# A change to a kernel

A Trainium2 kernel in Tile for eight cores. Each change is traced through the code before it is run; then its result is given, and at the end why.

## The inputs

From the reference program:

~~~python
kernel_name = 'mk_decoder_postln_d1_seqx_r4_33bc7c'
~~~

The reference program's inputs, by name, type and shape, before any split over the cores:

~~~text
x: bfloat16 [16, 256, 256]
ctx_2048: bfloat16 [16, 77, 512]
L0_attn_Wqkv: bfloat16 [256, 768]
L0_attn_Wproj: bfloat16 [256, 256]
L0_attn_bproj: bfloat16 [256]
L0_xattn_w_qkv: bfloat16 [768, 256]
L0_xattn_w_proj: bfloat16 [256, 256]
L0_xattn_b_proj: bfloat16 [256]
L0_ffn_router_w: bfloat16 [8, 256]
L0_ffn_router_b: bfloat16 [8]
L0_ffn_gate_w: bfloat16 [8, 1024, 256]
L0_ffn_up_w: bfloat16 [8, 1024, 256]
L0_ffn_down_w: bfloat16 [8, 256, 1024]
~~~

## The kernel

This version passes the check below.

~~~python
import contextlib
import concourse.bass as bass
import concourse.tile as tile
from concourse import mybir
from concourse.libnrt import PhysicalAddress, get_dma_mask_from_physical, logical_to_physical_core_id
FP32 = mybir.dt.float32
BF16 = mybir.dt.bfloat16
U32 = mybir.dt.uint32
AF = mybir.ActivationFunctionType
ALU = mybir.AluOpType
AX = mybir.AxisListType
B = 2
N = 256
C = 256
H = 16
D = 16
NC = 77
T = 4
E = 8
F = 1024
CAP = 96
MAIN = 64
REM = 32
EPS = 1e-5
NEG = -1e30
RC_MIN, RC_MAX = 1e-25, 1e25
GROUPS = [list(range(8))]
def input_shard_spec():
    all8 = ("core_a", "core_b", "hbm")
    return {
        "x": (all8, None, None),
        "ctx_2048": (all8, None, None),
        "L0_ffn_gate_w": (all8, None, None),
        "L0_ffn_up_w": (all8, None, None),
        "L0_ffn_down_w": (all8, None, None),
    }
def first_bits(mask, n):
    out = 0
    for _ in range(n):
        low = mask & -mask
        assert low, "too few engines"
        out |= low
        mask ^= low
    return out
def bc(ap, pos, n):
    v = ap.unsqueeze(pos)
    shape = list(v.shape)
    shape[pos] = n
    return v.to_broadcast(shape)
def kernel(tc, ins, outs):
    nc = tc.nc
    ins = {k: v[tuple(slice(None) for _ in v.shape)] for k, v in ins.items()}
    x, ctx = ins["x"], ins["ctx_2048"]
    out = outs[0][:, :, :]
    wqkv, wproj, bproj = ins["L0_attn_Wqkv"], ins["L0_attn_Wproj"], ins["L0_attn_bproj"]
    wqkv2, wproj2, bproj2 = ins["L0_xattn_w_qkv"], ins["L0_xattn_w_proj"], ins["L0_xattn_b_proj"]
    rw, rb = ins["L0_ffn_router_w"], ins["L0_ffn_router_b"]
    gw, uw, dw = ins["L0_ffn_gate_w"], ins["L0_ffn_up_w"], ins["L0_ffn_down_w"]
    with contextlib.ExitStack() as ctxs, tc.sbuf_pool(name="sb", bufs=1) as sb, tc.psum_pool(name="ps", bufs=1) as ps, \
         tc.manual_schedule(engines={mybir.EngineType.PE, mybir.EngineType.Activation}):
        def tl(name, shape, dt=BF16, tag=None, bufs=1):
            return sb.tile(shape, dt, name=name, tag=tag or name, bufs=bufs)
        def bank(tag, shape, dt=FP32):
            return ps.tile(shape, dt, name=tag, tag=tag, bufs={"sc": 2, "av": 2, "m": 2}[tag])
        queue = []
        now = [0]
        def later(n, fn):
            queue.append((now[0] + n, len(queue), fn))
        def tick():
            now[0] += 1
            while True:
                due = [q for q in queue if q[0] <= now[0]]
                if not due:
                    return
                q = min(due, key=lambda q: q[:2])
                queue.remove(q)
                q[2]()
        def flush():
            while queue:
                tick()
        X_sb = tl("X_sb", [128, B, 2, C])
        x_sb = [X_sb[:, b] for b in range(B)]
        w_qkv = tl("w_qkv", [128, 2, 768])
        nc.sync.dma_start(x_sb[0], x[0].rearrange("(u p) c -> p u c", p=128))
        nc.scalar.dma_start(w_qkv[:], wqkv.rearrange("(k p) c -> p k c", p=128))
        nc.sync.dma_start(x_sb[1], x[1].rearrange("(u p) c -> p u c", p=128))
        raw = tl("raw", [128, 6144])
        gw_n = raw[:, 0:2048].rearrange("p (k c) -> p k c", c=C)
        uw_n = raw[:, 2048:4096].rearrange("p (k c) -> p k c", c=C)
        dw_n = raw[:, 4096:6144].rearrange("p (k c) -> p k c", c=F)
        nc.sync.dma_start(gw_n, gw.rearrange("e (k p) c -> p (e k) c", p=128))
        nc.scalar.dma_start(uw_n, uw.rearrange("e (k p) c -> p (e k) c", p=128))
        nc.sync.dma_start(dw_n, dw.rearrange("e (k p) c -> p (e k) c", p=128))
        w_proj = tl("w_proj", [128, 2, C])
        nc.scalar.dma_start(w_proj[:], wproj.rearrange("(k p) c -> p k c", p=128))
        bp_bc = tl("bp_bc", [128, C])
        nc.sync.dma_start(bp_bc[:], bproj.partition_broadcast(128))
        w2_n = tl("w2_n", [128, 6, C])
        nc.sync.dma_start(w2_n[:], wqkv2.rearrange("(k p) c -> p k c", p=128))
        ctx_sb = tl("ctx_sb", [NC, B, 512])
        nc.sync.dma_start(ctx_sb[:], ctx.rearrange("b m c -> m b c"))
        wp2_n = tl("wp2_n", [128, 2, C])
        nc.sync.dma_start(wp2_n[:], wproj2.rearrange("(k p) c -> p k c", p=128))
        bp2_bc = tl("bp2_bc", [128, C])
        nc.sync.dma_start(bp2_bc[:], bproj2.partition_broadcast(128))
        rw_n = tl("rw_n", [E, C])
        nc.sync.dma_start(rw_n[:], rw)
        rb_n = tl("rb_n", [1, E])
        nc.sync.dma_start(rb_n[:], rb.unsqueeze(0))
        ones = tl("ones", [128, 128])
        nc.vector.memset(ones[:], 1.0)
        warm = bank("av", [128, 512])
        for _ in range(44):
            nc.tensor.matmul(warm[:, 0:64], ones[:], ones[:, 0:64], start=True, stop=True)
        ident = tl("ident", [128, 128])
        nc.gpsimd.affine_select(out=ident[:], in_=ones[:], pattern=[[-1, 128]], compare_op=ALU.is_equal,
                                fill=0.0, base=0, channel_multiplier=1)
        hmask = tl("hmask", [128, 8, 64])
        nc.gpsimd.memset(hmask[:], 1.0)
        nc.gpsimd.affine_select(out=hmask[:], in_=hmask[:], pattern=[[-16, 8], [0, 64]], compare_op=ALU.is_ge,
                                fill=0.0, base=0, channel_multiplier=1)
        nc.gpsimd.affine_select(out=hmask[:], in_=hmask[:], pattern=[[16, 8], [0, 64]], compare_op=ALU.is_ge,
                                fill=0.0, base=15, channel_multiplier=-1)
        neghalf = tl("neghalf", [128, 1], FP32)
        nc.gpsimd.memset(neghalf[:], -0.5)
        KS = [0, 56, 120, 176]
        band = tl("band", [80, 4, 64])
        nc.gpsimd.memset(band[:], 1.0)
        for j in range(4):
            off = KS[j] - 64 * j
            nc.gpsimd.affine_select(out=band[:, j, :], in_=band[:, j, :], pattern=[[1, 64]], compare_op=ALU.is_ge,
                                    fill=0.0, base=8 - off, channel_multiplier=-1)
            nc.gpsimd.affine_select(out=band[:, j, :], in_=band[:, j, :], pattern=[[-1, 64]], compare_op=ALU.is_ge,
                                    fill=0.0, base=8 + off, channel_multiplier=1)
        v1 = [tl(f"v1{b}", [128, 4, H, 17]) for b in range(B)]
        warm_act = tl("warm_act", [128, 1], FP32)
        V2 = tl("V2", [128, B, 2, H, 17])
        v2 = [V2[:, b] for b in range(B)]
        ve = tl("ve", [NC, B, H, 17])
        for t_ in (v1[0][:], v1[1][:], v2[0], v2[1], ve[:]):
            nc.gpsimd.memset(t_.rearrange("p a h e -> p (a h) e")[:, :, 16:17], 1.0)
        upper = tl("upper", [128, 128])
        nc.gpsimd.affine_select(out=upper[:], in_=ones[:], pattern=[[1, 128]], compare_op=ALU.is_gt,
                                fill=0.0, base=0, channel_multiplier=-1)
        iota_e = tl("iota_e", [128, E], FP32)
        nc.gpsimd.iota(iota_e[:], pattern=[[1, E]], base=0, channel_multiplier=0, allow_small_or_imprecise_dtypes=True)
        iota_s = tl("iota_s", [128, CAP])
        nc.gpsimd.iota(iota_s[:], pattern=[[1, CAP]], base=1, channel_multiplier=0, allow_small_or_imprecise_dtypes=True)
        X1b = tl("X1b", [128, B, 2, C], FP32)
        Xh = tl("Xh", [128, B, 2, C])
        Xl = tl("Xl", [128, B, 2, C])
        x1b, xh, xl = ([t_[:, b] for b in range(B)] for t_ in (X1b, Xh, Xl))
        w_gu = tl("w_gu", [128, E, 4096])
        early = tl("early", [128, E * 2048], tag="w_dn")
        w_mine = tl("w_mine", [128, 6144])
        w2T = tl("w2T", [128, 2, 768])
        wp2T = tl("wp2T", [128, 2, C])
        rwT = tl("rwT", [128, 2, E])
        keT = tl("keT", [128, 2, B, NC])
        def ln_stats(src):
            st = tl("st", [128, 6], FP32, bufs=4)
            nc.vector.bn_stats(st[:], src)
            mv = tl("mv", [128, 2], FP32, bufs=4)
            nc.vector.bn_aggr(mv[:], st[:])
            rs = tl("rs", [128, 1], FP32, bufs=4)
            nc.vector.tensor_scalar_add(rs[:], mv[:, 1:2], EPS)
            nc.gpsimd.tensor_tensor(rs[:], rs[:], neghalf[:], op=ALU.pow)
            return mv[:, 0:1], rs[:]
        def ln_stats2(srcs):
            st = tl("st2", [128, 2, 6], FP32)
            mv = tl("mv2", [128, 2, 2], FP32)
            rs = tl("rs2", [128, 2], FP32)
            for u in range(2):
                nc.vector.bn_stats(st[:, u, :], srcs[u])
            for u in range(2):
                nc.vector.bn_aggr(mv[:, u, :], st[:, u, :])
            nc.vector.tensor_scalar_add(rs[:], mv[:, :, 1], EPS)
            nc.gpsimd.tensor_tensor(rs[:], rs[:], neghalf[:].to_broadcast([128, 2]), op=ALU.pow)
            return [(mv[:, u, 0:1], rs[:, u:u + 1]) for u in range(2)]
        def normalise(eng, dst, src, mr):
            eng.tensor_scalar(dst, src, mr[0], mr[1], op0=ALU.subtract, op1=ALU.mult)
        def broadcast(dst, src):
            with tc.collective(replica_groups=GROUPS, shared_outs=[dst], sems=1) as cc:
                (recv,) = cc.sems
                inc = cc.remote_dma_broadcast_einops(dst, src, remote_sem=recv, repeat="R p f -> S p R f")
                cc.wait_inc(recv, inc, acquire=[dst])
        def to_rank0(cc, sem, dst, src):
            for arm in tc.SwitchCoreId([mybir.EngineType.Pool]):
                rank = arm.logical % 8
                root = logical_to_physical_core_id(arm.logical - rank, arm.node_id_4)
                pa = PhysicalAddress.from_phys(root, node_id=arm.node_id_4)
                mask = first_bits(get_dma_mask_from_physical(int(arm) % 128, root), 8)
                cc.remote_dma(dst[:, rank], src, remote_sem=sem, pid=pa.pnc, routing_id=pa.rid, dma_engine_mask=mask)
                if rank == 0:
                    cc.wait_inc(sem, 64, acquire=[dst])
        weight_tiles = {}
        def weights():
            for wi, wn in enumerate((gw_n, uw_n)):
                for k in range(2):
                    pt = bank("m", [128, 1024], BF16)
                    for f in range(8):
                        nc.tensor.transpose(pt[:, f * 128:(f + 1) * 128], wn[:, f, k * 128:(k + 1) * 128], ident[:])
                    dst = w_mine[:, wi * 2048 + k * 1024: wi * 2048 + (k + 1) * 1024]
                    (nc.scalar.copy if k else nc.vector.tensor_copy)(dst, pt[:])
                    yield
            broadcast(w_gu[:], w_mine[:, 0:4096])
            for g in range(2):
                pt = bank("m", [128, 1024], BF16)
                for f4 in range(4):
                    f = g * 4 + f4
                    for k in range(2):
                        nc.tensor.transpose(pt[:, f4 * 256 + k * 128: f4 * 256 + (k + 1) * 128],
                                            dw_n[:, k, f * 128:(f + 1) * 128], ident[:])
                dst = w_mine[:, 4096 + g * 1024: 4096 + (g + 1) * 1024]
                (nc.scalar.copy if g else nc.vector.tensor_copy)(dst, pt[:])
                yield
            w_dn = weight_tiles["dn"] = tl("w_dn", [128, E, 2048])
            broadcast(w_dn[:], w_mine[:, 4096:6144])
            yield
        def setup2():
            for b in range(B):
                nc.gpsimd.tensor_copy(ve[:, b, :, 0:16], ctx_sb[:, b, 256:512].rearrange("m (h d) -> m h d", d=16))
            for k in range(2):
                pt = bank("m", [128, 1024], BF16)
                for m in range(6):
                    nc.tensor.transpose(pt[:, m * 128:(m + 1) * 128], w2_n[:, m, k * 128:(k + 1) * 128], ident[:])
                (nc.scalar.copy if k else nc.vector.tensor_copy)(w2T[:, k, :], pt[:, 0:768])
                yield
            pt = bank("m", [128, 1024], BF16)
            for k in range(2):
                for m in range(2):
                    nc.tensor.transpose(pt[:, k * 256 + m * 128:k * 256 + (m + 1) * 128], wp2_n[:, m, k * 128:(k + 1) * 128], ident[:])
                nc.tensor.transpose(pt[:, 512 + k * 8:512 + k * 8 + 8], rw_n[:, k * 128:(k + 1) * 128], ident[0:E, 0:E])
            nc.vector.tensor_copy(wp2T[:].rearrange("p k c -> p (k c)"), pt[:, 0:512])
            nc.vector.tensor_copy(rwT[:].rearrange("p k c -> p (k c)"), pt[:, 512:528])
            yield
            pt = bank("m", [128, 1024], BF16)
            for a in range(2):
                for b in range(B):
                    o = (a * 2 + b) * 128
                    nc.tensor.transpose(pt[:, o:o + NC], ctx_sb[:, b, a * 128:(a + 1) * 128], ident[0:NC, 0:NC])
            ptv = pt[:, 0:512].rearrange("p (a b m) -> p a b m", a=2, b=2)[:, :, :, 0:NC]
            nc.vector.tensor_copy(keT[:], ptv)
            yield
        def fill(dst, n):
            for _ in range(n):
                nc.tensor.matmul(dst, ones[:], w2T[:, 0, 0:512], start=True, stop=True)
        def to_T(src, xT=None):
            xT = xT or tl("xT", [128, 2, 256], bufs=2)
            pt = bank("m", [128, 2, 2, 128], BF16)
            for k in range(2):
                for u in range(2):
                    nc.tensor.transpose(pt[:, k, u, :], src[:, u, k * 128:(k + 1) * 128], ident[:])
            nc.vector.tensor_copy(xT[:], pt[:].rearrange("p k u t -> p k (u t)"))
            return xT
        def project_q(xT, w, eng=None):
            q = tl("q", [128, 2, 256], bufs=2)
            pq = bank("m", [128, 2, 256])
            for a in range(2):
                for k in range(2):
                    nc.tensor.matmul(pq[:, a, :], w[:, k, a * 128:(a + 1) * 128], xT[:, k, :], start=k == 0, stop=k == 1)
            (eng or nc.scalar.copy)(q[:], pq[:])
            return q
        def per_head(q, b, into=None):
            qm_t = into if into is not None else tl("qm", [128, 4096]) if b == 0 else tl("qm1", [128, 6144], tag="raw")
            qm = qm_t[:, 0:4096].rearrange("p (a h q) -> p a h q", a=2, h=8)
            for a in range(2):
                nc.vector.tensor_mul(qm[:, a].rearrange("p h (r q) -> p h r q", r=4),
                                     bc(q[:, a, :].rearrange("p (r q) -> p r q", r=4), 1, 8), bc(hmask[:], 2, 4))
            return qm
        def project_k(xT, w, kT=None, eng=None):
            kT = kT or tl("kT", [128, 2, 256], bufs=2)
            pq = bank("m", [128, 2, 256])
            for a in range(2):
                for k in range(2):
                    nc.tensor.matmul(pq[:, a, :], w[:, k, 256 + a * 128:256 + (a + 1) * 128], xT[:, k, :], start=k == 0, stop=k == 1)
            (eng or nc.scalar.copy)(kT[:], pq[:])
            return kT
        rcs = tl("rcs", [128, B, 4, H], FP32)
        def recip(av, rc):
            nc.vector.reciprocal(rc, av[:, 0:H * 17].rearrange("p (h e) -> p h e", e=17)[:, :, 16])
        def attn_tail(av, rc, w, resid, done, into=None, lag=later):
            avv = av[:, 0:H * 17].rearrange("p (h e) -> p h e", e=17)
            ao = tl("ao", [128, H, 16], bufs=2)
            nc.vector.tensor_mul(ao[:], avv[:, :, 0:16], bc(rc, 2, 16))
            tail_rest(ao, w, resid, done, lag, into)
        def tail_rest(ao, w, resid, done, lag, into=None):
            def step2():
                pt = bank("m", [128, 2, 128], BF16)
                for k in range(2):
                    nc.tensor.transpose(pt[:, k, :], ao[:].rearrange("p h d -> p (h d)")[:, k * 128:(k + 1) * 128], ident[:])
                aoT = tl("aoT", [128, 2, 128], bufs=2)
                (nc.vector.tensor_copy if w is wp2T else nc.scalar.copy)(aoT[:], pt[:])
                def step3():
                    pp = bank("m", [128, C])
                    for k in range(2):
                        nc.tensor.matmul(pp[:], aoT[:, k, :], w[:, k, :], start=k == 0, stop=k == 1)
                    if into is not None:
                        nc.vector.tensor_add(into, pp[:], resid)
                        return
                    y = tl("y", [128, C], FP32, bufs=2)
                    nc.vector.tensor_add(y[:], pp[:], resid)
                    done(y, ln_stats(y[:]))
                later(1, step3) if lag is not now_ else step3()
            lag(1, step2)
        def now_(n, fn):
            fn()
        def x1_done(h, r, y, mr):
            normalise(nc.vector, h, y[:], mr)
            normalise(nc.vector, r, y[:], mr)
            nc.gpsimd.tensor_add(r, r, bp2_bc[:])
        def x2_done(h, l, y, mr):
            f = tl("x2f", [128, C], FP32, bufs=2)
            normalise(nc.vector, f[:], y[:, 0:C], mr)
            nc.gpsimd.tensor_copy(h, f[:])
            nc.gpsimd.tensor_sub(l, f[:], h)
        def x2_pair(b):
            mr = ln_stats2([Y2[:, u, :] for u in range(2)])
            for u in range(2):
                f = tl("x2f", [128, C], FP32, bufs=2)
                eng = nc.gpsimd if b else nc.vector
                normalise(eng, f[:], Y2[:, u, :], mr[u])
                if b:
                    eng.tensor_copy(xh[b][:, u, :], f[:])
                else:
                    normalise(eng, xh[b][:, u, :], Y2[:, u, :], mr[u])
                nc.gpsimd.tensor_sub(xl[b][:, u, :], f[:], xh[b][:, u, :])
        def p1_proj(b, st):
            for u in range(2):
                nc.gpsimd.tensor_add(x1b[b][:, u, :], x_sb[b][:, u, :], bp_bc[:])
            xT = to_T(x_sb[b])
            yield
            q = project_q(xT, w_qkv)
            if b:
                st["q_all"] = q
            else:
                st["q"] = per_head(q, b)
            yield
            st["k"] = project_k(xT, w_qkv)
            yield
            for jp in range(2):
                pv = bank("m", [128, 2, 256])
                for j2 in range(2):
                    c0 = KS[jp * 2 + j2]
                    for k in range(2):
                        nc.tensor.matmul(pv[0:80, j2, :], xT[:, k, c0:c0 + 80], w_qkv[:, k, 512:768], start=k == 0, stop=k == 1)
                (nc.vector.tensor_copy if jp else nc.scalar.copy)(
                    v1[b][0:80, 2 * jp:2 * jp + 2, :, 0:16], pv[0:80].rearrange("p j (h d) -> p j h d", d=16))
                yield
        def p1_attn(b, st):
            qT, kT = st["q"], st["k"]
            for jp in range(2):
                cell = {}
                for blk in range(2):
                    sc = bank("sc", [128, 2, 8, 64])
                    for j2 in range(2):
                        j = jp * 2 + j2
                        nc.tensor.matmul(sc[0:80, j2], kT[:, blk, KS[j]:KS[j] + 80], qT[:, blk, :, 64 * j:64 * j + 64],
                                         start=True, stop=True)
                    pT = tl("pT", [128, 1024], bufs=3)
                    pv = pT[0:80].rearrange("p (j h q) -> p j h q", j=2, h=8)
                    nc.scalar.activation(pv, sc[0:80], AF.Exp, scale=0.25)
                    nc.vector.tensor_mul(pv, pv, bc(band[:, 2 * jp:2 * jp + 2, :], 2, 8))
                    def do_av(blk=blk, pv=pv, jp=jp, cell=cell):
                        if blk == 0:
                            cell["av"] = bank("av", [128, 512])
                        av = cell["av"]
                        for h8 in range(8):
                            h = blk * 8 + h8
                            for j2 in range(2):
                                nc.tensor.matmul(av[64 * j2:64 * j2 + 64, h * 17:(h + 1) * 17], pv[:, j2, h8, :],
                                                 v1[b][0:80, jp * 2 + j2, h, :], start=True, stop=True, tile_position=(0, 64 * j2))
                        if blk == 1:
                            recip(av, rcs[:, b, jp, :])
                            attn_tail(av, rcs[:, b, jp, :], w_proj, x1b[b][:, jp, :], lambda y, mr, u=jp: x1_done(xh[b][:, u, :], x1b[b][:, u, :], y, mr),
                                      None, later if b * jp == 0 else lambda n, fn: later(n + 1, fn))
                    later(2, do_av)
                    tick()
                    yield
        def p2_proj(b, st):
            x1T = to_T(xh[b])
            dve = nc.vector.tensor_copy if b else None
            yield
            if b == 0:
                fill(bank("m", [128, 512])[:], 2)
            st["q"] = per_head(project_q(x1T, w2T, dve), b)
            yield
            st["k"] = project_k(x1T, w2T, None, dve)
            yield
            pv = bank("m", [128, 2, 256])
            for u in range(2):
                for k in range(2):
                    nc.tensor.matmul(pv[:, u, :], x1T[:, k, u * 128:(u + 1) * 128], w2T[:, k, 512:768], start=k == 0, stop=k == 1)
            nc.vector.tensor_copy(v2[b][:, :, :, 0:16], pv[:].rearrange("p u (h d) -> p u h d", d=16))
            yield
        def p2_attn(b, st):
            qT, kT = st["q"], st["k"]
            cell = {}
            first = [True, True]
            for kb in range(3):
                kp = NC if kb == 0 else 128
                for blk in range(2):
                    for hh in range(2):
                        sc = bank("sc", [128, 4, 256])
                        lhs = keT[:, blk, b, :] if kb == 0 else kT[:, blk, (kb - 1) * 128:kb * 128]
                        for h2 in range(2):
                            h0 = hh * 4 + h2 * 2
                            nc.tensor.matmul(sc[0:kp, 2 * h2:2 * h2 + 2, :], lhs, qT[:, blk, h0:h0 + 2, :], start=True, stop=True)
                        pT = tl("pT", [128, 1024], bufs=3)
                        nc.scalar.activation(pT[0:kp], sc[0:kp].rearrange("p h q -> p (h q)"), AF.Exp, scale=0.25)
                        def do_av(kb=kb, kp=kp, blk=blk, hh=hh, pT=pT):
                            if not cell:
                                cell["av"] = [bank("av", [128, 512]) for _ in range(2)]
                            for h4 in range(4):
                                h = blk * 8 + hh * 4 + h4
                                vv = ve[:, b, h, :] if kb == 0 else v2[b][:, kb - 1, h, :]
                                for u in range(2):
                                    o = h4 * 256 + u * 128
                                    nc.tensor.matmul(cell["av"][u][:, h * 17:(h + 1) * 17], pT[0:kp, o:o + 128], vv,
                                                     start=first[u], stop=kb == 2, skip_group_check=True)
                                    first[u] = False
                            if kb == 2 and blk == 1 and hh == 1:
                                for u in range(2):
                                    recip(cell["av"][u], rcs[:, b, 2 + u, :])
                                if b:
                                    next(r0)
                                    fill(bank("m", [128, 512])[:], 5)
                                    next(g)
                                for u in range(2):
                                    if b:
                                        nc.vector.tensor_mul(AO2[:, u], cell["av"][u][:, 0:H * 17].rearrange("p (h e) -> p h e", e=17)[:, :, 0:16],
                                                             bc(rcs[:, b, 2 + u, :], 2, 16))
                                    else:
                                        attn_tail(cell["av"][u], rcs[:, b, 2 + u, :], wp2T, x1b[b][:, u, :], None, Y2[:, u, :],
                                                  lambda n, fn: later(n + 1, fn))
                                if b == 0:
                                    later(5, lambda: x2_pair(0))
                        later(3 if kb == 0 and blk == 0 and hh == 0 else 2, do_av)
                        tick()
                        yield
        def guard(st, redo):
            rc = rcs[:].rearrange("p b a h -> p (b a h)")
            ge = tl("rc_ge", [128, 128], FP32, tag="y", bufs=2)
            nc.vector.tensor_scalar(ge[:], rc, RC_MIN, None, op0=ALU.is_ge)
            ok = tl("rc_ok", [128, 128], tag="ao", bufs=2)
            nc.vector.scalar_tensor_tensor(ok[:], rc, RC_MAX, ge[:], op0=ALU.is_le, op1=ALU.mult)
            pk = bank("m", [128, 128])
            nc.tensor.matmul(pk[0:1, :], ones[:, 0:1], ok[:], start=True, stop=True)
            n_ok = tl("n_ok", [1, 1], mybir.dt.int32)
            nc.vector.tensor_reduce(n_ok[:], pk[0:1, :], axis=AX.X, op=ALU.min)
            yield
            flag = st["flag"] = nc.values_load(n_ok[0:1, 0:1], min_val=0, max_val=128)
            yield
            with tc.If(flag < 128):
                with tc.For_i(0, B) as b:
                    true_max(b)
                redo()
                nc.scalar.activation(warm_act[:], neghalf[:], AF.Silu)
            yield
        def true_max(b):
            def of(t, *idx):
                v = t[(slice(None), bass.ds(b, 1)) + idx]
                names = "abcd"[:len(idx)]
                return v.rearrange("p o " + " ".join(names) + " -> p (o " + names[0] + ") " + " ".join(names[1:]))
            def row(t, u):
                return t[:, bass.ds(b, 1), bass.ds(u, 1), :].rearrange("p o a c -> p (o a c)")
            def scratch(name, cols, dt):
                t = tl(name, [128, 1024 // (2 if dt == FP32 else 1)], dt, tag="pT", bufs=3)
                return t[:, 0:cols]
            def heads(ao, kT, qm, u, ctx, mask):
                nk = 256 + (NC if ctx else 0)
                chunks = [(0, 128), (128, 128)] + ([(256, NC)] if ctx else [])
                with tc.For_i(0, 2) as blk:
                    with tc.For_i(0, 8) as h:
                        sc = bank("m", [128, 512])
                        lhs = qm[:, bass.ds(blk * 8 + h, 1), bass.ds(u * 128, 128)].rearrange("p o q -> p (o q)")
                        nc.tensor.matmul(sc[:, 0:256], lhs, kT[:, bass.ds(blk, 1), :].rearrange("p o k -> p (o k)"), start=True, stop=True)
                        if ctx:
                            nc.tensor.matmul(sc[:, 256:nk], lhs, keT[:, bass.ds(blk, 1), bass.ds(b, 1), :].rearrange("p o a m -> p (o a m)"),
                                             start=True, stop=True)
                        s_sb = scratch("s_sb", nk, FP32)
                        if mask is None:
                            nc.vector.tensor_copy(s_sb, sc[:, 0:nk])
                        else:
                            nc.vector.tensor_add(s_sb, sc[:, 0:nk], mask[:, bass.ds(u, 1), :].rearrange("p o k -> p (o k)"))
                        mx = tl("mx", [128, 1], FP32)
                        nc.vector.tensor_reduce(mx[:], s_sb, axis=AX.X, op=ALU.max)
                        nc.vector.tensor_scalar_mul(mx[:], mx[:], -0.25)
                        p_sb = scratch("p_sb", nk, BF16)
                        nc.scalar.activation(p_sb, s_sb, AF.Exp, bias=mx[:], scale=0.25)
                        pt = bank("m", [128, 3, 128], BF16)
                        for i, (c0, n) in enumerate(chunks):
                            nc.tensor.transpose(pt[0:n, i, :], p_sb[:, c0:c0 + n], ident[:])
                        pT = scratch("p_T", 384, BF16).rearrange("p (i q) -> p i q", i=3)
                        nc.vector.tensor_copy(pT[:, 0:2, :], pt[:, 0:2, :])
                        if ctx:
                            nc.vector.tensor_copy(pT[0:NC, 2, :], pt[0:NC, 2, :])
                        ov = bank("m", [128, 17])
                        for i, (c0, n) in enumerate(chunks):
                            hd = bass.ds(blk * 8 + h, 1)
                            vs = V2[:, bass.ds(b, 1), i, hd, :] if i < 2 else ve[:, bass.ds(b, 1), hd, :]
                            nc.tensor.matmul(ov[:], pT[0:n, i, :], vs[0:n].rearrange("p o a d -> p (o a d)"),
                                             start=i == 0, stop=i == len(chunks) - 1)
                        ri = tl("ri", [128, 1], FP32)
                        nc.vector.reciprocal(ri[:], ov[:, 16:17])
                        nc.vector.tensor_scalar_mul(ao[:, bass.ds(blk * 8 + h, 1), :].rearrange("p o d -> p (o d)"), ov[:, 0:16], ri[:])
            kT = tl("kT", [128, 2, 256], bufs=2)
            xT = tl("xT", [128, 2, 256], bufs=2)
            qm_t = tl("qm", [128, 4096])
            def attention(src, w, w_out, ctx, mask, done):
                to_T(src, xT)
                per_head(project_q(xT, w), 0, qm_t)
                project_k(xT, w, kT)
                pv = bank("m", [128, 2, 256])
                for u in range(2):
                    for k in range(2):
                        nc.tensor.matmul(pv[:, u, :], xT[:, k, u * 128:(u + 1) * 128], w[:, k, 512:768], start=k == 0, stop=k == 1)
                nc.vector.tensor_copy(of(V2, slice(None), slice(None), slice(0, 16)), pv[:].rearrange("p u (h d) -> p u h d", d=16))
                with tc.For_i(0, 2) as u:
                    ao = tl("ao", [128, H, 16], bufs=2)
                    heads(ao, kT, qm_t[:].rearrange("p (h q) -> p h q", h=16), u, ctx, mask)
                    if ctx:
                        nc.vector.tensor_copy(AO2[:, bass.ds(u, 1)].rearrange("p o h d -> p (o h) d"), ao[:])
                    tail_rest(ao, w_out, row(X1b, u), lambda y, mr: done(u, y, mr), now_)
            mask = tl("bandq", [128, 2, 256], FP32, tag="x2T")
            nc.gpsimd.memset(mask[:], 0.0)
            for u in range(2):
                nc.gpsimd.affine_select(out=mask[:, u, :], in_=mask[:, u, :], pattern=[[1, 256]], compare_op=ALU.is_ge,
                                        fill=NEG, base=8 - 128 * u, channel_multiplier=-1)
                nc.gpsimd.affine_select(out=mask[:, u, :], in_=mask[:, u, :], pattern=[[-1, 256]], compare_op=ALU.is_ge,
                                        fill=NEG, base=8 + 128 * u, channel_multiplier=1)
            nc.gpsimd.tensor_add(of(X1b, slice(None), slice(None)), of(X_sb, slice(None), slice(None)), bc(bp_bc[:], 1, 2))
            attention(of(X_sb, slice(None), slice(None)), w_qkv, w_proj, False, mask,
                      lambda u, y, mr: x1_done(row(Xh, u), row(X1b, u), y, mr))
            def redo_done(u, y, mr):
                x2_done(row(Xh, u), row(Xl, u), y, mr)
            attention(of(Xh, slice(None), slice(None)), w2T, wp2T, True, None,
                      redo_done)
        def route(b, st, redo=False):
            pt = bank("m", [128, 2, 2, 2, 128], BF16)
            for s, src in enumerate((xh[b], xl[b])):
                for u in range(2):
                    for k in range(2):
                        nc.tensor.transpose(pt[:, s, u, k, :], src[:, u, k * 128:(k + 1) * 128], ident[:])
            x2T = tl("x2T", [128, 2, 2, 2, 128])
            for s in range(2):
                (nc.scalar.copy if b else nc.vector.tensor_copy)(x2T[:, s], pt[:, s])
            yield
            lgp = bank("m", [128, 2, E])
            for u in range(2):
                nc.tensor.matmul(lgp[:, u, :], ones[0:1, :], rb_n[:], start=True, stop=False)
                for s in range(2):
                    for k in range(2):
                        nc.tensor.matmul(lgp[:, u, :], x2T[:, s, u, k, :], rwT[:, k, :], start=False, stop=s == 1 and k == 1)
            m8 = tl("m8", [128, 2, 8], FP32)
            i8 = tl("i8", [128, 2, 8], U32)
            for u in range(2):
                nc.vector.max(m8[:, u, :], lgp[:, u, :])
                nc.vector.max_index(i8[:, u, :], m8[:, u, :], lgp[:, u, :])
            oh = tl("oh", [128, 2, 2, E], FP32)
            nc.vector.tensor_tensor(oh[:], bc(bc(iota_e[:], 1, 2), 1, 2), bc(i8[:, :, 0:2], 3, E), op=ALU.is_equal)
            oh1, oh2 = oh[:, :, 0, :], oh[:, :, 1, :]
            A = tl("A", [128, 2, E])
            nc.vector.tensor_add(A[:], oh1, oh2)
            yield
            pos_w = bank("m", [128, 512])
            pos_t = pos_w[:, 0:4 * E].rearrange("p (a e) -> p a e", e=E)
            pos = pos_t[:, 0:2, :]
            nc.tensor.matmul(pos, upper[:], A[:], start=True, stop=False, skip_group_check=True)
            nc.tensor.matmul(pos[:, 1, :], ones[:], A[:, 0, :], start=False, stop=True, skip_group_check=True)
            for u in range(2):
                nc.tensor.matmul(pos_t[0:1, 2, :], ones[:, 0:1], A[:, u, :], start=u == 0, stop=u == 1, skip_group_check=True)
            posm = st.get("posm") or tl("posm", [128, 2, E], bufs=2)
            nc.vector.scalar_tensor_tensor(posm[:], pos, 1.0, A[:], op0=ALU.add, op1=ALU.mult)
            cnt = st.get("cnt") or tl("cnt", [1, E + 1], mybir.dt.int32, bufs=2)
            nc.vector.tensor_copy(cnt[:, 0:E], pos_t[0:1, 2, :])
            nc.vector.tensor_reduce(cnt[:, E:E + 1], pos_t[0:1, 2, :], axis=AX.X, op=ALU.max)
            st["cnt"], st["posm"] = cnt, posm
            Pm_t = tl("Pm_t", [128, 4, H, 17], tag="v10")
            Pr_t = tl("Pr_t", [128, 4, H, 17], tag="v11")
            Pm = Pm_t[:].rearrange("p a h d -> p (a h d)")[:, 0:1024].rearrange("p (u e s) -> p u e s", u=2, e=E)
            Pr = Pr_t[:].rearrange("p a h d -> p (a h d)")[:, 0:512].rearrange("p (u e s) -> p u e s", u=2, e=E)
            for u in range(2):
                nc.vector.tensor_tensor(Pm[:, u], bc(iota_s[:, 0:MAIN], 1, E), bc(posm[:, u, :], 2, MAIN), op=ALU.is_equal)
                nc.vector.tensor_tensor(Pr[:, u], bc(iota_s[:, MAIN:CAP], 1, E), bc(posm[:, u, :], 2, REM), op=ALU.is_equal)
            d = tl("d", [128, 2], FP32)
            nc.gpsimd.tensor_sub(d[:], m8[:, :, 0], m8[:, :, 1])
            th = tl("th", [128, 2], FP32)
            nc.scalar.activation(th[:], d[:], AF.Tanh, scale=0.5)
            gate = st["gate"] = st.get("gate") or tl("gate", [128, 2, E], FP32, bufs=2)
            nc.gpsimd.tensor_sub(gate[:], oh1, oh2)
            nc.gpsimd.tensor_mul(gate[:], gate[:], bc(th[:], 2, E))
            nc.gpsimd.tensor_add(gate[:], gate[:], A[:])
            gateb = tl("gateb", [128, 2, E])
            nc.gpsimd.tensor_scalar_mul(gateb[:], gate[:], 0.5)
            G_t = st["G_t"] = st.get("G_t") or tl("G_t", [128, 6, C], tag="w2_n")
            G_v = G_t[:].rearrange("p a c -> p (a c)").rearrange("p (u f) -> p u f", u=2)
            Gm = G_v[:, :, 0:512].rearrange("p u (e s) -> p u e s", e=E)
            Gr = G_v[:, :, 512:768].rearrange("p u (e s) -> p u e s", e=E)
            for u in range(2):
                nc.gpsimd.tensor_mul(Gm[:, u], Pm[:, u], bc(gateb[:, u, :], 2, MAIN))
                nc.gpsimd.tensor_mul(Gr[:, u], Pr[:, u], bc(gateb[:, u, :], 2, REM))
            st["G"] = Gm, Gr
            yield
            xg = st.get("xg") or tl("xg", [128, 2, E, CAP], bufs=2)
            st["xg"] = xg
            for P, n, s0 in ((Pm, MAIN, 0), (Pr, REM, MAIN)):
                for k in range(2):
                    px = bank("m", [128, E, n])
                    for u in range(2):
                        nc.tensor.matmul(px[:], xh[b][:, u, k * 128:(k + 1) * 128], P[:, u].rearrange("p e s -> p (e s)"),
                                         start=u == 0, stop=u == 1)
                    (nc.vector.tensor_copy if not redo and (k if b else n == MAIN and k == 0) else nc.scalar.copy)(xg[:, k, :, s0:s0 + n], px[:])
                    yield
        def weights_T(b, st):
            Gm, Gr = st["G"]
            WT_t = tl("WT", [128, 6, 256]) if b else tl("WT0", [128, 8, 256], tag="X1b")
            WTc = [WT_t[:, c, :] for c in range(6)]
            st["WT"] = WTc
            for c in range(6):
                pt = bank("m", [128, 256], BF16)
                for u in range(2):
                    src = Gm[:, u, 2 * c:2 * c + 2, :] if c < 4 else Gr[:, u, 4 * (c - 4):4 * (c - 4) + 4, :]
                    nc.tensor.transpose(pt[:, u * 128:(u + 1) * 128], src.rearrange("p e s -> p (e s)"), ident[:])
                (nc.scalar.copy if b else nc.vector.tensor_copy)(WTc[c], pt[:])
                yield
        def ffn(b, st):
            xg = st["xg"]
            cell = {}
            hts = {}
            def scatter(c, ysb, last):
                if not cell:
                    acc = cell["acc"] = bank("av", [128, 2, C])
                    for s, src in enumerate((xh[b], xl[b])):
                        nc.tensor.matmul(acc[:].rearrange("p u c -> p (u c)"), ident[:], src.rearrange("p u c -> p (u c)"),
                                         start=s == 0, stop=False, skip_group_check=True)
                for u in range(2):
                    nc.tensor.matmul(cell["acc"][:, u, :], st["WT"][c][:, u * 128:(u + 1) * 128], ysb[:],
                                     start=False, stop=last, skip_group_check=True)
            def down(c):
                es = [2 * c, 2 * c + 1] if c < 4 else range(4 * (c - 4), 4 * (c - 4) + 4)
                s0, n = (0, MAIN) if c < 4 else (MAIN, REM)
                yp = bank("m", [128, C])
                for f in range(8):
                    for q, e in enumerate(es):
                        nc.tensor.matmul(yp[n * q:n * q + n, :], hts[e][:, f, s0:s0 + n],
                                         weight_tiles["dn"][:, e, f * 256:(f + 1) * 256],
                                         start=f == 0, stop=f == 7, tile_position=(0, n * q), skip_group_check=True)
                ysb = tl("ysb", [128, C], bufs=2)
                nc.scalar.copy(ysb[:], yp[:])
                later(1, lambda: scatter(c, ysb, c == 5))
            def overflow():
                most = st["most"]
                with tc.If(most + (128 - st["flag"]) * N > CAP):
                    xT = to_T(xh[b])
                    with tc.For_i(0, E) as e:
                        n = nc.values_load(st["cnt"][0:1, bass.ds(e, 1)], min_val=0, max_val=N)
                        with tc.If(n > CAP):
                            hO_t = tl("hO", [128, 4096], tag="qm")
                            hO = hO_t[:, 0:2048].rearrange("p (f t) -> p f t", f=8)
                            for f2 in range(4):
                                gu = bank("sc", [128, 2, 2, 256])
                                for w in range(2):
                                    for q in range(2):
                                        for k in range(2):
                                            o = w * 2048 + k * 1024 + (f2 * 2 + q) * 128
                                            nc.tensor.matmul(gu[:, w, q, :], w_gu[:, bass.ds(e, 1), o:o + 128].rearrange("p o f -> p (o f)"),
                                                             xT[:, k, :], start=k == 0, stop=k == 1)
                                sg = tl("sgO", [128, 1024], tag="pT", bufs=3)
                                sv = sg[:, 0:512].rearrange("p (q t) -> p q t", q=2)
                                nc.scalar.activation(sv, gu[:, 0], AF.Silu)
                                nc.vector.tensor_mul(hO[:, 2 * f2:2 * f2 + 2, :], sv, gu[:, 1])
                            for u in range(2):
                                yp = bank("m", [128, C])
                                for f in range(8):
                                    nc.tensor.matmul(yp[:], hO[:, f, u * 128:(u + 1) * 128],
                                                     weight_tiles["dn"][:, bass.ds(e, 1), f * 256:(f + 1) * 256].rearrange("p o c -> p (o c)"),
                                                     start=f == 0, stop=f == 7)
                                yo = tl("yO", [128, 1024], tag="pT", bufs=3)
                                nc.scalar.copy(yo[:, 0:C], yp[:])
                                go = tl("go", [128, 1], FP32)
                                nc.vector.tensor_scalar(go[:], st["posm"][:, u, bass.ds(e, 1)], float(CAP), 0.5, op0=ALU.is_gt, op1=ALU.mult)
                                nc.vector.tensor_mul(go[:], go[:], st["gate"][:, u, bass.ds(e, 1)])
                                dg = tl("dg", [128, 1024], tag="pT", bufs=3)
                                nc.vector.tensor_scalar_mul(dg[:, 0:128], ident[:], go[:])
                                nc.tensor.matmul(cell["acc"][:, u, :], dg[:, 0:128], yo[:, 0:C], start=False, stop=False,
                                                 skip_group_check=True)
            st["overflow"] = overflow
            for e in range(E):
                if e == 3 and b == 0:
                    overflow()
                hT = tl("hT", [128, 8, CAP], bufs=6)
                hts[e] = hT
                for f2 in range(2):
                    gu = bank("sc", [128, 2, 512])
                    guv = gu[:, :, 0:4 * CAP].rearrange("p w (q s) -> p w q s", q=4)
                    for w in range(2):
                        for q in range(4):
                            f = f2 * 4 + q
                            for k in range(2):
                                o = w * 2048 + k * 1024 + f * 128
                                nc.tensor.matmul(guv[:, w, q, :], w_gu[:, e, o:o + 128], xg[:, k, e, :], start=k == 0, stop=k == 1)
                    sg = tl("sg", [128, 4, CAP], bufs=2)
                    nc.scalar.activation(sg[:], guv[:, 0], AF.Silu)
                    nc.vector.tensor_mul(hT[:, 4 * f2:4 * f2 + 4, :], sg[:], guv[:, 1])
                    if f2 == 1 and e % 2:
                        later(2, lambda c=e // 2: down(c))
                    if f2 == 1 and e % 4 == 3:
                        later(3, lambda c=4 + e // 4: down(c))
                    tick()
                    yield
            st["cell"] = cell
        def landing(b, st):
            ev_t = tl(f"every{b}", [128, 6144], tag="raw" if b == 0 else "w_mine")
            st["ev"] = ev = ev_t[:, 0:16 * C].rearrange("p (r f) -> p r f", r=8)
            zero = tl("zero", [128, 1], bufs=2)
            nc.scalar.mul(zero[:], ones[:, 0:1], 0.0)
            for r in range(8):
                nc.gpsimd.tensor_copy(ev[:, r], zero[:].to_broadcast([128, 2 * C]))
        def finish(b, st):
            acc = st["cell"]["acc"]
            res = x_sb[b]
            mr = ln_stats2([acc[:, u, :] for u in range(2)])
            for u in range(2):
                if b and u:
                    nb = tl("nb", [128, 1], FP32)
                    nc.vector.scalar_tensor_tensor(nb[:], mr[u][0], -1.0, mr[u][1], op0=ALU.mult, op1=ALU.mult)
                    nc.scalar.activation(res[:, u, :], acc[:, u, :], AF.Identity, bias=nb[:], scale=mr[u][1])
                else:
                    normalise(nc.vector, res[:, u, :], acc[:, u, :], mr[u])
            ev = st["ev"]
            to_rank0(home_cell["cc"], home_cell["cc"].sems[b], ev, res.rearrange("p t c -> p (t c)"))
            ov = out.rearrange("(r b) (u p) c -> b u p r c", b=2, p=128)
            ev4 = ev.rearrange("p r (t c) -> p r t c", c=C)
            for u in range(2):
                (nc.scalar if b and u else nc.sync).dma_start(ov[b, u], ev4[:, :, u, :])
            yield
        s1, s2, s3 = [{}, {}], [{}, {}], [{}, {}]
        def idle(n):
            for _ in range(n):
                yield
        def take(g, n):
            for _ in range(n):
                next(g)
                yield
        def load(st):
            st["most"] = nc.values_load(st["cnt"][0:1, E:E + 1], min_val=0, max_val=N)
            yield
        def tails():
            while queue:
                tick()
                yield
        def pairs(g):
            for _ in g:
                next(g, None)
                yield
        def chain(*gs):
            for g in gs:
                yield from g
        def interleave(main, side, per=1):
            for _ in main:
                for _ in range(per):
                    next(side, None)
            for _ in side:
                pass
        def run(g, ticks=False):
            for _ in g:
                if ticks:
                    tick()
        run(p1_proj(0, s1[0]))
        wt = weights()
        interleave(p1_attn(0, s1[0]), take(wt, 4))
        run(p1_proj(1, s1[1]), ticks=True)
        s1[1]["q"] = per_head(s1[1]["q_all"], 1, early)
        a1 = p1_attn(1, s1[1])
        interleave(a1, chain(setup2(), wt), 2)
        run(p2_proj(0, s2[0]))
        landing(1, s3[1])
        Y2 = tl("Y2", [128, 2, C], FP32, tag="ctx_sb")
        AO2 = tl("AO2", [128, 2, H, 16], tag="AO2")
        interleave(p2_attn(0, s2[0]), chain(idle(8), p2_proj(1, s2[1])))
        r0, r1 = route(0, s3[0]), route(1, s3[1])
        g = guard(s3[0], lambda: run(route(0, s3[0], True)))
        interleave(p2_attn(1, s2[1]), chain(idle(7), take(r0, 3), idle(1), take(r0, 1)))
        tick()
        nc.scalar.activation(warm_act[:], neghalf[:], AF.Silu)
        run(r0)
        flush()
        next(g)
        run(load(s3[0]))
        next(g)
        w0, w1 = weights_T(0, s3[0]), weights_T(1, s3[1])
        for u in range(2):
            tail_rest(AO2[:, u], wp2T, x1b[1][:, u, :], None, later, Y2[:, u, :])
        def late_ln():
            x2_pair(1)
            yield
        home_cell = {}
        def open_home():
            landing(0, s3[0])
            home_cell["cc"] = ctxs.enter_context(
                tc.collective(replica_groups=GROUPS, shared_outs=[s3[0]["ev"], s3[1]["ev"]], sems=2))
            yield
        interleave(ffn(0, s3[0]), chain(idle(2), late_ln(), pairs(w0), open_home(), take(r1, 2), idle(1), take(r1, 1), idle(1), pairs(r1)))
        interleave(ffn(1, s3[1]), chain(pairs(w1), idle(2), finish(0, s3[0])))
        s3[1]["flag"] = s3[0]["flag"]
        run(load(s3[1]))
        flush()
        s3[1]["overflow"]()
        run(finish(1, s3[1]))
        ctxs.close()
~~~

## The check

Each version is built for the chip and then run in the instruction-level simulator with its race detector on. The run must end, and the outputs must be finite and agree with the reference within bounds. A version can fail by a data race, a semaphore race, a deadlock, NaN or inf, wrong values, a read of memory that it has not written, or a refusal by the build. The simulator fills memory that was never written with NaN and refuses most reads of bytes that still belong to an earlier tile. Tile gives a tile its slot at its first write; tiles of one tag take their slots in the order in which the code first writes them, while other ready work may be reordered; a deadlock over slots is found when the kernel is built.

## Change 1, to the kernel above

~~~diff
--- before.py
+++ after.py
@@ -184,15 +184,17 @@
                 (recv,) = cc.sems
                 inc = cc.remote_dma_broadcast_einops(dst, src, remote_sem=recv, repeat="R p f -> S p R f")
                 cc.wait_inc(recv, inc, acquire=[dst])
-        def to_rank0(cc, sem, dst, src):
+        def to_rank0(cc, sends):
             for arm in tc.SwitchCoreId([mybir.EngineType.Pool]):
                 rank = arm.logical % 8
                 root = logical_to_physical_core_id(arm.logical - rank, arm.node_id_4)
                 pa = PhysicalAddress.from_phys(root, node_id=arm.node_id_4)
                 mask = first_bits(get_dma_mask_from_physical(int(arm) % 128, root), 8)
-                cc.remote_dma(dst[:, rank], src, remote_sem=sem, pid=pa.pnc, routing_id=pa.rid, dma_engine_mask=mask)
+                for sem, dst, src in sends:
+                    cc.remote_dma(dst[:, rank], src, remote_sem=sem, pid=pa.pnc, routing_id=pa.rid, dma_engine_mask=mask)
                 if rank == 0:
-                    cc.wait_inc(sem, 64, acquire=[dst])
+                    for sem, dst, _ in sends:
+                        cc.wait_inc(sem, 64, acquire=[dst])
         weight_tiles = {}
         def weights():
             for wi, wn in enumerate((gw_n, uw_n)):
@@ -711,29 +713,40 @@
                     yield
             st["cell"] = cell
         def landing(b, st):
-            ev_t = tl(f"every{b}", [128, 6144], tag="raw" if b == 0 else "w_mine")
-            st["ev"] = ev = ev_t[:, 0:16 * C].rearrange("p (r f) -> p r f", r=8)
+            if b == 0:
+                ev_t = tl("every0", [128, 6144], tag="raw")
+                st["ev"] = [ev_t[:, 0:16 * C].rearrange("p (r f) -> p r f", r=8)]
+            else:
+                ev_t = tl("every1", [128, 6144], tag="w_mine")
+                ev_u = tl("every1u", [128, 8 * C])
+                st["ev"] = [t.rearrange("p (r f) -> p r f", r=8) for t in (ev_t[:, 0:8 * C], ev_u[:])]
             zero = tl("zero", [128, 1], bufs=2)
             nc.scalar.mul(zero[:], ones[:, 0:1], 0.0)
-            for r in range(8):
-                nc.gpsimd.tensor_copy(ev[:, r], zero[:].to_broadcast([128, 2 * C]))
+            for ev in st["ev"]:
+                for r in range(8):
+                    nc.gpsimd.tensor_copy(ev[:, r], zero[:].to_broadcast([128, ev.shape[2]]))
         def finish(b, st):
             acc = st["cell"]["acc"]
-            res = x_sb[b]
-            mr = ln_stats2([acc[:, u, :] for u in range(2)])
-            for u in range(2):
-                if b and u:
-                    nb = tl("nb", [128, 1], FP32)
-                    nc.vector.scalar_tensor_tensor(nb[:], mr[u][0], -1.0, mr[u][1], op0=ALU.mult, op1=ALU.mult)
-                    nc.scalar.activation(res[:, u, :], acc[:, u, :], AF.Identity, bias=nb[:], scale=mr[u][1])
-                else:
+            cc = home_cell["cc"]
+            evs = st["ev"]
+            ov = out.rearrange("(r b) (u p) c -> b u p r c", b=2, p=128)
+            if b == 0:
+                res = x_sb[0]
+                mr = ln_stats2([acc[:, u, :] for u in range(2)])
+                for u in range(2):
                     normalise(nc.vector, res[:, u, :], acc[:, u, :], mr[u])
-            ev = st["ev"]
-            to_rank0(home_cell["cc"], home_cell["cc"].sems[b], ev, res.rearrange("p t c -> p (t c)"))
-            ov = out.rearrange("(r b) (u p) c -> b u p r c", b=2, p=128)
-            ev4 = ev.rearrange("p r (t c) -> p r t c", c=C)
-            for u in range(2):
-                (nc.scalar if b and u else nc.sync).dma_start(ov[b, u], ev4[:, :, u, :])
+                to_rank0(cc, [(cc.sems[0], evs[0], res.rearrange("p t c -> p (t c)"))])
+                ev4 = evs[0].rearrange("p r (t c) -> p r t c", c=C)
+                for u in range(2):
+                    nc.sync.dma_start(ov[0, u], ev4[:, :, u, :])
+            else:
+                mr = [ln_stats(acc[:, u, :]) for u in range(2)]
+                res = [tl(f"res{u}", [128, C]) for u in range(2)]
+                for u in range(2):
+                    normalise(nc.vector, res[u][:], acc[:, u, :], mr[u])
+                to_rank0(cc, [(cc.sems[1 + u], evs[u], res[u][:]) for u in range(2)])
+                for u in range(2):
+                    (nc.scalar if u else nc.sync).dma_start(ov[1, u], evs[u])
             yield
         s1, s2, s3 = [{}, {}], [{}, {}], [{}, {}]
         def idle(n):
@@ -799,7 +812,7 @@
         def open_home():
             landing(0, s3[0])
             home_cell["cc"] = ctxs.enter_context(
-                tc.collective(replica_groups=GROUPS, shared_outs=[s3[0]["ev"], s3[1]["ev"]], sems=2))
+                tc.collective(replica_groups=GROUPS, shared_outs=s3[0]["ev"] + s3[1]["ev"], sems=3))
             yield
         interleave(ffn(0, s3[0]), chain(idle(2), late_ln(), pairs(w0), open_home(), take(r1, 2), idle(1), take(r1, 1), idle(1), pairs(r1)))
         interleave(ffn(1, s3[1]), chain(pairs(w1), idle(2), finish(0, s3[0])))
~~~

### Trace

1. Hunks, in order.
 - `to_rank0(cc, sends)`: takes a list of (sem, dst, src). It issues all sends in one switch arm, then waits on each semaphore at rank 0.
 - `landing`: b = 0 keeps `every0` (tag `raw`), now in a one-element list. b = 1 keeps `every1` [128, 6144] on tag `w_mine` but uses only columns 0:2048, and adds a tile `every1u` [128, 8 * C] with its own tag. The zero fill loops over the list.
 - `finish`: b = 0 behaves as before with list indexing. b = 1 uses `ln_stats` twice, new tiles `res0` and `res1` [128, C] in place of `x_sb[1]`, two sends on `sems[1]` and `sems[2]`, and one output DMA per half. The `nb` tile and the ScalarE Identity normalisation go.
 - `open_home`: `shared_outs` is the concatenated list of three APs, and `sems=3`.

2. `to_rank0`. For b = 0 the list has one entry, so the sequence is one remote DMA and then `wait_inc(sem, 64)`. For b = 1 each rank sends u = 0 on `sems[1]` and u = 1 on `sems[2]`. Can a wait be met by the other send's increments? Each half has its own semaphore. Eight senders with an eight-engine mask give 8 x 8 = 64, and that count follows engines, not bytes, so half-sized payloads still reach 64. The line `mask = first_bits(..., 8)` is unchanged and closes this.

3. Shapes of the b = 1 sends. `evs[0]` is `ev_t[:, 0:2048]` viewed as p, r = 8, f = 256, and `evs[1]` is `ev_u[:]` viewed the same way. `dst[:, rank]` is [128, 256], and `res[u][:]` is [128, 256]. They match. For the output, `ov[1, u]` is [128, 8, 256] and so is `evs[u]`. They match.

4. Zero fill. `landing(1)` runs after `p2_proj(0)`, when `wt` is exhausted and both broadcasts that read `w_mine` have been traced. The fill for b = 1 is 2 x 8 copies of width `ev.shape[2]` = 256. The source is `zero[:]`, [128, 1], broadcast to [128, 256]. For b = 0 the width is 512, as before. Every landing byte that a later DMA reads is therefore written locally first. Columns 2048:6144 of `every1` are unwritten, but no view in the list covers them.

5. Opening the collective. `landing(0, s3[0])` runs just before `tc.collective`, and `landing(1)` ran much earlier, so `s3[0]["ev"] + s3[1]["ev"]` is a list of three defined APs. `sems=3` supplies indices 0, 1 and 2. The indices used are 0 and `1 + u`, so none is out of range.

6. `finish(1)` arithmetic. `ln_stats(acc[:, u, :])` reads [128, 256] fp32 of PSUM with `bn_stats`, as `ln_stats2` did. It uses tags `st`, `mv` and `rs` with 4 buffers, and two sets are live. The `pow` stays on GpSimd over SBUF operands only, so the Trainium skill's rule that GpSimd cannot touch PSUM is respected. `normalise(nc.vector, res[u][:], acc[:, u, :], mr[u])` takes one PSUM tensor input and an SBUF output, with both [P, 1] scalars fp32. Legal. The removed `nb` path has no other reader.

7. Space. What does the new code add per partition? `every1u` is 2048 x 2 = 4096 B. `res0` and `res1` are 512 B each, so 1024 B. Tag `nb` goes, minus 32 B when padded. `every1` keeps shape 6144, so tag `w_mine` does not shrink, and `st2`, `mv2` and `rs2` are still used for b = 0. Growth is about 5088 B. The passing kernel shares tags widely (`early` on `w_dn`, `Y2` on `ctx_sb`, `G_t` on `w2_n`, `WT0` on `X1b`), so the total has to be formed.

8. The sum for the old kernel in bytes, tags sized to their maximum and small ones rounded to 32.
 - `X_sb` 2048, `w_qkv` 3072, `raw` 12288, `w_proj` 1024, `bp_bc` 512, `w2_n` 3072, `ctx_sb` 2048, `wp2_n` 1024, `bp2_bc` 512, `rw_n` 512, `rb_n` 32: 26144.
 - `ones` 256, `ident` 256, `hmask` 1024, `neghalf` 32, `band` 512, `v10` and `v11` 4352, `warm_act` 32, `V2` 2176, `ve` 1088, `upper` 256, `iota_e` 32, `iota_s` 192: 10208, running 36352.
 - `X1b` 4096, `Xh` 2048, `Xl` 2048, `w_gu` 65536, `w_dn` 32768, `w_mine` 12288, `w2T` 3072, `wp2T` 1024, `rwT` 32, `keT` 640: 123552, running 159904.
 - `st`, `mv`, `rs` 384, the pair versions 128, `xT` 2048, `q` 2048, `qm` 8192, `kT` 2048, `rcs` 512, `ao` 1024, `aoT` 1024, `y` 2048, `x2f` 2048, `pT` 6144: 27648, running 187552.
 - `n_ok`, `mx`, `ri` 96, `x2T` 2048, `m8`, `i8`, `oh`, `A` 288, `posm` and `cnt` 192, `d`, `th`, `gate`, `gateb` 224, `xg` 6144, `WT` 3072, `ysb` 1024, `hT` 6 x 1536 = 9216, `go` 32, `sg` 1536, `zero` 64, `nb` 32, `AO2` 1024: 24992, running 212544.

9. Against the limit. The Trainium skill's SBUF page gives 224 KiB active less 16 KiB of DMA-descriptor scratch, about 208 KiB = 212992 B. The old total of 212544 leaves 448 B, which agrees with its passing. The new total is 212544 + 5088 = 217632, which is 4640 B over. Could rounding hide the excess? Dropping all padding of the small tiles saves under 1 KiB, which is far less than 4640. Even `every1u` alone would overrun.

10. Could the new tiles take a released slot? `tl` passes `tag=tag or name`, so `every1u`, `res0` and `res1` are new tags with one buffer each, in the single pool `sb`, which stays open for the whole kernel. No other tag's bytes are offered to them. The overrun stands.

11. Remaining order questions, briefly. For b = 1 the output DMAs read `evs[u]` after `wait_inc(..., acquire=[dst])`, each half under its own semaphore. The two DMA queues write disjoint row halves of `out`. No fault appears there.

12. Weighing. Data flow, semaphores and shapes of the split send hold up. The one fault found is certain on every schedule and is met before anything runs: the SBUF pool needs about 4.5 KiB more per partition than is available, because `every1u` was added while `every1` kept its full `w_mine` size. The forecast is a refusal by the build for lack of space.

Verdict before the run: the build refuses it (chance of passing: 6 in 100).

### Result

The version was refused by the build.

~~~text
ValueError: Not enough space for pool "sb" with 212.53125 kb per partition, max_allocated=0 in MemoryType.SB. There was 207.8740234375 kb per partition left
Pool allocated at kernel.py:74
~~~

## Trying a fix

Steps 7 to 10 found this fault. Pool "sb" asks for 212.53125 kb, their 217632 B; the message's 207.8740234375 kb left is about 212863 B, slightly under step 9's 212992. The repair must drop `every1u`, `res0` and `res1`: the `w_mine` tile holds both landing halves, and `x_sb[1]` holds both results.

~~~diff
--- before.py
+++ after.py
@@ -719,6 +719,5 @@
             else:
                 ev_t = tl("every1", [128, 6144], tag="w_mine")
-                ev_u = tl("every1u", [128, 8 * C])
-                st["ev"] = [t.rearrange("p (r f) -> p r f", r=8) for t in (ev_t[:, 0:8 * C], ev_u[:])]
+                st["ev"] = [ev_t[:, u * 8 * C:(u + 1) * 8 * C].rearrange("p (r f) -> p r f", r=8) for u in range(2)]
             zero = tl("zero", [128, 1], bufs=2)
             nc.scalar.mul(zero[:], ones[:, 0:1], 0.0)
@@ -742,8 +741,8 @@
             else:
                 mr = [ln_stats(acc[:, u, :]) for u in range(2)]
-                res = [tl(f"res{u}", [128, C]) for u in range(2)]
+                res = [x_sb[1][:, u, :] for u in range(2)]
                 for u in range(2):
-                    normalise(nc.vector, res[u][:], acc[:, u, :], mr[u])
-                to_rank0(cc, [(cc.sems[1 + u], evs[u], res[u][:]) for u in range(2)])
+                    normalise(nc.vector, res[u], acc[:, u, :], mr[u])
+                to_rank0(cc, [(cc.sems[1 + u], evs[u], res[u]) for u in range(2)])
                 for u in range(2):
                     (nc.scalar if u else nc.sync).dma_start(ov[1, u], evs[u])
~~~

Removing 4096 + 1024 B leaves 212512 B, or 207.53125 kb, about 351 B below the limit. The halves use disjoint columns 0:2048 and 2048:4096, both zero-filled, and each keeps its semaphore and count of 64. The new risk is that `shared_outs` now names two regions of one tile, which no printed passing line does; a hidden fault in the three-semaphore collective is also possible. Both are judged smaller than the chance that it passes. Chance of passing: 80 in 100.

The patched version passed the check.

The run confirms that the pool fits and that both regions of `every1` work in `shared_outs`; the patched version was not run on a chip. The patch cures the fault for the check and keeps both sends, their semaphores and the per-half output DMAs. It gives up only the separate tiles. "The repair must drop `every1u`, `res0` and `res1`" is too strong: `res0` and `res1` could also stay on an existing tag that is large enough for them and free by then. Neither hunk was tested alone.

## Why change 1 failed

Each tag in pool `sb` reserves its largest tile times `bufs`, and all tags together must fit the space that the build reports; the limit comes from the message. Before the change, `finish(1)` wrote into `x_sb[1]` and its landing buffer used tag `w_mine`, so neither the results nor that buffer added a tag. The old total was 319 B inside the limit, so `every1u` alone, or the `res` pair alone, would overrun.

On a chip. The build refuses this version, so no program exists and nothing reaches a chip.

The trace in hindsight. Steps 7 to 10 decided it: the growth, the sum, the limit and the new tags. The new total in step 9 equals the message's figure exactly, which settles the question of rounding.

Step 9 is false in "about 208 KiB = 212992 B": the build had about 212863 B. Hence "leaves 448 B" should be 319 B, and "4640 B over" should be 4769 B. Step 12's "about 4.5 KiB more" should be about 4.66 KiB.

Step 7's reason in "`every1` keeps shape 6144, so tag `w_mine` does not shrink" is wrong, and step 12 repeats it. The tile `w_mine` alone holds the tag at 12288 B, whatever the shape of `every1`. The figure of 5088 B is not affected.

Step 2's "count follows engines, not bytes" was assumed when it was written. The patched version passed with half-sized sends and a wait for 64 on each semaphore, with the three-semaphore collective and with two `ln_stats` calls in `finish(1)`. That bears out steps 2, 5 and 6 for the check.

To carry over. When a change adds tiles under new tags to a pool, add up every tag in bytes, at its largest tile times `bufs`, and compare the sum with the space that is left for the pool. Count an old tag at the largest shape declared on it, even when a later tile on it uses fewer columns.
